# A change to a kernel

A Trainium2 kernel in raw Bass. Each change is traced through the code before it is run; then its result is given, and at the end why.

## The inputs

From the reference program:

~~~python
kernel_name = 'mk_prb_d1_jaxref_r8_e9d5bd'
_drawn_inputs = setup_inputs
def setup_inputs(seed: int=0):
    np.random.seed(seed)
    _w = jnp.asarray
    def _L0_attn_setup():
        import jax, jax.numpy as jnp
        import numpy as np
        EMB, KDIM, B, S = (128, 64, 8, 256)
        key = jax.random.key(seed)
        kx, kq, kk, kv1, kv2 = jax.random.split(key, 5)
        def xavier(k, shape):
            fan_in, fan_out = shape
            lim = (6.0 / (fan_in + fan_out)) ** 0.5
            return jax.random.uniform(k, shape, jnp.float32, -lim, lim)
        return {'x': jax.random.normal(kx, (B, S, EMB), jnp.float32), 'w_q': xavier(kq, (EMB, KDIM)), 'w_k': xavier(kk, (EMB, KDIM)), 'w_v1': xavier(kv1, (EMB, KDIM)), 'w_v2': xavier(kv2, (KDIM, EMB))}
    _L0_attn_in = _L0_attn_setup()
    def _L0_ffn_setup():
        import jax, jax.numpy as jnp
        import numpy as np
        E = 16
        H = 128
        F = 256
        TOP_K = 1
        B, S = (2, 128)
        key = jax.random.key(seed)
        ks = jax.random.split(key, 7)
        s = 0.02
        return {'hidden_states': jax.random.normal(ks[0], (B, S, H), jnp.float32), 'w_router': jax.random.normal(ks[1], (E, H), jnp.float32) * s, 'gate_up_proj': jax.random.normal(ks[2], (E, H, 2 * F), jnp.float32) * s, 'down_proj': jax.random.normal(ks[3], (E, F, H), jnp.float32) * s, 'w_gate': jax.random.normal(ks[4], (F, H), jnp.float32) * s, 'w_up': jax.random.normal(ks[5], (F, H), jnp.float32) * s, 'w_down': jax.random.normal(ks[6], (H, F), jnp.float32) * s}
    _L0_ffn_in = _L0_ffn_setup()
    _d = {'L0_attn_x': _L0_attn_in['x'], 'L0_attn_w_q': _L0_attn_in['w_q'], 'L0_attn_w_k': _L0_attn_in['w_k'], 'L0_attn_w_v1': _L0_attn_in['w_v1'], 'L0_attn_w_v2': _L0_attn_in['w_v2'], 'L0_ffn_w_router': _L0_ffn_in['w_router'], 'L0_ffn_gate_up_proj': _L0_ffn_in['gate_up_proj'], 'L0_ffn_down_proj': _L0_ffn_in['down_proj'], 'L0_ffn_w_gate': _L0_ffn_in['w_gate'], 'L0_ffn_w_up': _L0_ffn_in['w_up'], 'L0_ffn_w_down': _L0_ffn_in['w_down']}
    _x0 = _d['L0_attn_x']
    _d['L0_attn_x'] = jax.random.normal(jax.random.fold_in(jax.random.key(seed), 1), (4, 1024, 128), dtype=_x0.dtype)
    del _x0
    return _d
def setup_inputs(seed=0):
    import zlib
    import numpy as np
    out = dict(_drawn_inputs(seed))
    spreads = {}
    factors = {'L0_ffn_w_router': 8.0,
     'L0_ffn_gate_up_proj': 8.0,
     'L0_ffn_down_proj': 8.0,
     'L0_ffn_w_gate': 6.961,
     'L0_ffn_w_up': 6.905,
     'L0_ffn_w_down': 6.879}
    for name, (base, spread) in spreads.items():
        noise = np.random.default_rng([zlib.crc32(name.encode()), seed]).standard_normal(out[name].shape)
        drawn = base * np.exp(spread * noise) if base else spread * noise
        out[name] = jnp.asarray(drawn.astype(out[name].dtype))
    for name, factor in factors.items():
        out[name] = (out[name] * factor).astype(out[name].dtype)
    return out
~~~

## The kernel

This version passes the check below. Parts that the changes do not touch are left out, as marked.

~~~python
from contextlib import ExitStack
import numpy as np
import concourse.bass as bass
import concourse.mybir as mybir
from concourse.alu_op_type import AluOpType as ALU
ACT = mybir.ActivationFunctionType
AX = mybir.AxisListType
F32 = mybir.dt.float32
F32R = mybir.dt.float32r
BF16 = mybir.dt.bfloat16
I32 = mybir.dt.int32
U32 = mybir.dt.uint32
U16 = mybir.dt.uint16
P = 128
GT = 4
GC = GT * P
EPS = 1e-5
MASKED = -3.0e38
NO_TOKEN = 1 << 20
def build(nc, x, w_small, w_gate_up, w_down, scratch, out):
    B, S, EMB = x.shape
    NT = B * S // P
    NG = NT // GT
    BT = S // P
    BG = BT // GT
    NE, FE = w_down.shape[1], w_down.shape[2]
    KD = 64
    FC = FE // P
    NS = scratch.shape[0] // P
    NP = NS // 2
    ROW = P + 1
    VR = P + NE
    EB = NE // B
    assert NP % 6 == 0 and NE == 1 << CODE and EMB == P and BG == 2 and FC == 2 and w_gate_up.shape[2] == GC
    V10, QK0 = 0, VR
    GATE0 = QK0 + 2 * KD
    UP0 = GATE0 + FE
    DOWN0 = UP0 + FE
    V20 = DOWN0 + FC * P
    WS = V20 + P
    assert w_small.shape[1] == WS
    STEPS = GT + 2 * GT
    with ExitStack() as ctx:
        top = [(nc.sbuf_base + 31) // 32 * 32]
        def size(shape, dt):
            n = 2 if dt in (BF16, U16) else 4
            for d in shape[1:]:
                n *= d
            return (n + 31) // 32 * 32
        def sb(name, shape, dt=F32):
            t = nc.alloc_sbuf_tensor_at(name, shape, dt, offset=top[0])
            top[0] += size(shape, dt)
            return t
        def overlay(start, parts):
            got = []
            for name, shape, dt in parts:
                got.append(nc.alloc_sbuf_tensor_at(name, shape, dt, offset=start))
                start += size(shape, dt)
            return got, start
        res = sb("res", [P, NT, P])
        rows = sb("rows", [P, NT, ROW])
        qk_all = sb("qk_all", [P, NT * P])
        vr_all = sb("vr_all", [P, NT, VR])
        weh = sb("weh", [P, NE, 2 * FE], F32R)
        we_raw = nc.alloc_sbuf_tensor_at("we_raw", [P, NE, 2 * FE], F32, offset=top[0])
        wel = sb("wel", [P, NE, 2 * FE], F32R)
        wed = sb("wed", [P, NE, FE])
        identf = sb("identf", [P, P])
        identb = sb("identb", [P, P], BF16)
        causal = sb("causal", [P, P], BF16)
        before = sb("before", [P, P], BF16)
        onesb = sb("onesb", [P, P], BF16)
        lastf = sb("lastf", [P, NE])
        upto = sb("upto", [P, NE, NE])
        slotno = sb("slotno", [P, NS])
        stats = sb("stats", [P, BT, 6])
        total, mean, diff, sq, m2, both, var, rstd = [sb(f"ln{i}", [P, BT]) for i in range(8)]
        minus_half = sb("minus_half", [P, GT])
        table_use = sb("table_use", [P, 1])
        highest, score = sb("highest", [P, NT]), sb("score", [P, NT])
        onehot = sb("onehot", [P, NT, NE], BF16)
        slot = sb("slot", [P, NT], U32)
        pair_code = sb("pair_code", [1, 2 + NP + 2])
        step_experts = sb("step_experts", [1, NP + 2], U16)
        ids = sb("ids", [P, NS], U32)
        blank = sb("blank", [P, ROW])
        xe = [sb(f"xe{q}", [P, 2, ROW]) for q in range(2)]
        q_raw = sb("q_raw", [P, S])
        q_hl = sb("q_hl", [P, S], F32R)
        k_raw = sb("k_raw", [P, S])
        k_hi, k_lo = sb("k_hi", [P, S], F32R), sb("k_lo", [P, S], F32R)
        negmax, den, rden = sb("negmax", [P, BT]), sb("den", [P, BT]), sb("rden", [P, BT])
        att_start = top[0]
        ws_raw = sb("ws_raw", [P, WS])
        wsh = sb("wsh", [P, DOWN0 - QK0], F32R)
        wsl = sb("wsl", [P, DOWN0 - QK0], F32R)
        a, a_end = overlay(top[0], [(f"xn{u}", [P, GT, P], F32) for u in range(2)]
                           + [(f"xth{u}", [P, GC], F32R) for u in range(2)]
                           + [(f"xtl{u}", [P, GC], F32R) for u in range(2)]
                           + [(f"sg{c}", [P, GC], F32) for c in range(FC)]
                           + [(f"h{c}", [P, GC], F32) for c in range(FC)]
                           + [("hot_eq", [P, BT, NE], F32), ("hot_sel", [P, BT, NE], F32),
                              ("hot_first", [P, BT], F32), ("xt", [P, GC], F32)])
        (xn, xth, xtl, sg, h), (hot_eq, hot_sel, hot_first, xt) = [a[2 * n:2 * n + 2] for n in range(5)], a[10:]
        c, c_end = overlay(att_start, [(f"prob{i}", [P, (i + 1) * P], F32) for i in range(BT)]
                           + [(f"pt{n}", [P, GC], F32) for n in range(2)])
        prob, pt = c[:BT], c[BT:]
        (rt_eq, rt_sel, rt_ranks, rt_small), b_end = overlay(c_end, [
            ("rt_eq", [P, NS, NE], F32), ("rt_sel", [P, NE, NE], F32), ("rt_ranks", [P, NT, NE], F32),
            ("rt_small", [P, 2, NE], F32)])
        rt_counts = rt_eq[:, 0:NT, :]
        d, d_end = overlay(att_start, [(f"xeh{q}", [P, 2, P], F32R) for q in range(2)]
                           + [(f"xel{q}", [P, 2, P], F32R) for q in range(2)]
                           + [(f"esg{q}", [P, 2, FE], F32) for q in range(2)]
                           + [(f"eh{q}", [P, 2, FE], F32) for q in range(2)]
                           + [(f"eht{q}", [P, 2, FC, P], F32) for q in range(2)]
                           + [(f"y{q}", [P, 2, P], F32) for q in range(2)])
        xeh, xel, esg, eh, eht, y = [d[2 * n:2 * n + 2] for n in range(6)]
        assert max(a_end, b_end, d_end) <= nc.sbuf_usable_end, (a_end, b_end, d_end, nc.sbuf_usable_end)
        def psum(name, cols):
            return ctx.enter_context(nc.psum_tensor(name, [P, cols], F32))
        big = [psum(f"big{n}", 2 * GC) for n in range(2)]
        mid = [psum(f"mid{n}", GC) for n in range(2)]
        acc = [psum(f"acc{n}", GC) for n in range(2)]
        def sem(name, n=None):
            if n is None:
                return ctx.enter_context(nc.semaphore(name))
            return [ctx.enter_context(nc.semaphore(f"{name}{i}")) for i in range(n)]
        x_group_loaded = sem("x_group_loaded", 2)
        x_loaded, we_loaded, wed_loaded = sem("x_loaded", B), sem("we_loaded", B), sem("wed_loaded")
        ws_loaded = sem("ws_loaded")
        blanked, scratch_blank = sem("blanked"), sem("scratch_blank")
        const_made, const_step = sem("const_made"), sem("const_step")
        ws_split, ws_hi = sem("ws_split"), sem("ws_hi")
        v12_done, v12_kept = sem("v12_done"), sem("v12_kept")
        ln_step, var_ready, rstd_ready = sem("ln_step"), sem("var_ready"), sem("rstd_ready")
        xn_ready, rows_kept, xt_done = sem("xn_ready", 2), sem("rows_kept", 2), sem("xt_done", 2)
        xt_kept = sem("xt_kept", 2)
        xth_ready, xtl_ready = sem("xth_ready", 2), sem("xtl_ready", 2)
        vr_done, vr_kept = sem("vr_done", 2), sem("vr_kept", 2)
        qk_done, qk_kept = sem("qk_done", 2), sem("qk_kept", 2)
        gu_done, sg_ready, h_ready = sem("gu_done", 2), sem("sg_ready", 2), sem("h_ready", 2)
        ffn_done, shared_added = sem("ffn_done"), sem("shared_added", 2)
        top_ready, tanh_ready, score_ready = sem("top_ready"), sem("tanh_ready"), sem("score_ready")
        hot_step, onehot_ready = sem("hot_step"), sem("onehot_ready")
        weh_ready, wel_ready = sem("weh_ready"), sem("wel_ready")
        rt_step, ranked, ranks_kept = sem("rt_step"), sem("ranked"), sem("ranks_kept")
        slots_ready, experts_ready = sem("slots_ready"), sem("experts_ready")
        row_sent = sem("row_sent")
        raw_ready, q_hi_ready, q_lo_ready = sem("raw_ready"), sem("q_hi_ready"), sem("q_lo_ready")
        k_hi_ready, k_lo_ready = sem("k_hi_ready"), sem("k_lo_ready")
        s_done, max_ready, exp_done = sem("s_done"), sem("max_ready"), sem("exp_done")
        pt_done, pt_ready, pv_done = sem("pt_done"), sem("pt_ready"), sem("pv_done")
        rden_ready, att_added, out_written = sem("rden_ready"), sem("att_added", 2), sem("out_written")
        xe_loaded, ids_kept = sem("xe_loaded", 2), sem("ids_kept")
        xet_done, xeh_ready, xel_ready = sem("xet_done"), sem("xeh_ready"), sem("xel_ready")
        egu_done, esg_ready, eh_ready = sem("egu_done"), sem("esg_ready"), sem("eh_ready")
        eht_done, eht_ready = sem("eht_done"), sem("eht_ready")
        ey_done, y_ready, y_added = sem("ey_done"), sem("y_ready"), sem("y_added", 2)
        primed = [ffn_done, *xt_done, *rows_kept, *h_ready, *shared_added, *vr_kept, *qk_kept, s_done, k_lo_ready,
                  pv_done, pt_done, rden_ready, exp_done, pt_ready, *att_added]
        out_rows = out.rearrange("b s e -> (b s) e")
        out_tiles = out_rows.rearrange("(t p) e -> p t e", p=P)
        x_tiles = x.rearrange("b (t p) e -> p (b t) e", p=P)
        block = ctx.enter_context(nc.Block())
        def flat(ap):
            return ap.rearrange("p a b -> p (a b)")
        def spread(ap, n):
            return ap[:, :, None].to_broadcast([ap.shape[0], ap.shape[1], n])
        def repeat(ap, n):
            return ap[:, None, :].to_broadcast([ap.shape[0], n, ap.shape[1]])
        def phase_a(eng, step):
            step(0, True)
            with eng.Fori(1, B - 1) as b:
                step(b, True)
            step(B - 1, False)
        def phase_c(eng, first_half, second_half, routing=None):
            first_half(0, True)
            if routing:
                routing()
            with eng.Fori(1, B) as b:
                second_half(b - 1, b)
                first_half(b, False)
            second_half(B - 1, None)
        def phase_d(eng, step):
            for p in range(4):
                step(p, p % 2)
            with eng.Fori(0, (NP - 6) // 6) as i:
                for k in range(6):
                    step(6 * i + 4 + k, k % 2, True)
            for p in range(NP - 2, NP + 2):
                step(p, p % 2)
        def live(p, loop):
            return loop or 0 <= p < NP
        def used(p):
            return 1 if isinstance(p, int) and p == NP - 1 else 2
        @block.sync
        def _(sp):
            def load_x(b):
                sp.dma_start(res[:, b * BT:(b + 1) * BT, :], x_tiles[:, b * BT:(b + 1) * BT, :]
                             ).then_inc(x_loaded[b], 16)
            def load_x_group(u):
                t = slice(u * GT, (u + 1) * GT)
                sp.dma_start(res[:, t, :], x_tiles[:, t, :]).then_inc(x_group_loaded[u], 16)
            for u in range(2):
                load_x_group(u)
            sp.dma_start(ws_raw[:, :], w_small).then_inc(ws_loaded, 16)
            load_x(1)
            for b in range(B):
                if b >= 2:
                    load_x(b)
                e = slice(b * EB, (b + 1) * EB)
                sp.dma_start(we_raw[:, e, :], w_gate_up[:, e, :]).then_inc(we_loaded[b], 16)
            sp.wait_ge(blanked, 2)
            sp.dma_start(scratch.rearrange("(t p) r -> p t r", p=P),
                         blank[:, None, :].to_broadcast([P, NS, ROW])).then_inc(scratch_blank, 16)
            sp.dma_start(wed[:, :, :], w_down).then_inc(wed_loaded, 16)
            def load_raw(col):
                for half in range(2):
                    at_half = slice(half * KD, (half + 1) * KD)
                    sp.dma_start(q_raw[at_half, :], qk_all[0:KD, bass.ds(col, S)]).then_inc(raw_ready, 16)
                    sp.dma_start(k_raw[at_half, :], qk_all[KD:P, bass.ds(col, S)]
                                 ).then_inc(raw_ready, 16)
            def store(t):
                sp.dma_start(out_tiles[:, bass.ds(t, GT), :], res[:, bass.ds(t, GT), :]).then_inc(out_written, 16)
            for u in range(2):
                sp.wait_ge(qk_kept[u], FIRST + 1)
            load_raw(0)
            for u in range(2):
                sp.wait_ge(qk_kept[u], FIRST + B)
            sp.wait_ge(q_lo_ready, 2)
            sp.wait_ge(k_lo_ready, FIRST + 2)
            load_raw(S)
            with sp.Fori(1, B - 1) as b:
                col = sp.snap((b + 1) * S)
                out_tile = [sp.snap((b - 1) * BT + g * GT) for g in range(BG)]
                sp.wait_ge(att_added[0], FIRST + b)
                store(out_tile[0])
                sp.wait_ge(k_lo_ready, FIRST + 2 * b + 2)
                load_raw(col)
                sp.wait_ge(att_added[1], FIRST + b)
                store(out_tile[1])
            for g in range(BG):
                sp.wait_ge(att_added[g], FIRST + B - 1)
                store((B - 2) * BT + g * GT)
            sp.wait_ge(row_sent, 16 * NT)
            def load_rows(first_slot, q):
                sp.dma_start(xe[q][:, :, :],
                             scratch[bass.ds(first_slot, 2 * P), :].rearrange("(v p) r -> p v r", p=P)
                             ).then_inc(xe_loaded[q], 16)
            def store_last(g):
                sp.wait_ge(att_added[g], FIRST + B)
                store((B - 1) * BT + g * GT)
            for p in range(4):
                if p >= 2:
                    sp.wait_ge(xet_done, p - 1)
                    sp.wait_ge(ids_kept, p - 1)
                load_rows(p * 2 * P, p % 2)
                if p == 1:
                    store_last(0)
            store_last(1)
            with sp.Fori(2, NP // 2) as i:
                first_slot = [sp.snap((2 * i + q) * 2 * P) for q in range(2)]
                used = [sp.snap(2 * i + q - 1) for q in range(2)]
                for q in range(2):
                    sp.wait_ge(xet_done, used[q])
                    sp.wait_ge(ids_kept, used[q])
                    load_rows(first_slot[q], q)
            sp.wait_ge(out_written, 16 * B * BG)
            sp.wait_ge(scratch_blank, 16)
            for q in range(2):
                sp.wait_ge(y_added[q], 16 * (NP - q))
        @block.gpsimd
        def _(pool):
            for s in primed:
                pool.sem_inc(s, FIRST)
            pool.memset(identf[:, :], 0.0).then_inc(const_step, 1)
            pool.memset(minus_half[:, :], -0.5).then_inc(const_made, 1)
            pool.wait_ge(const_step, 1)
            pool.affine_select(out=identf[:, :], in_=identf[:, :], compare_op=ALU.not_equal, fill=1.0, base=0,
                               pattern=[[-1, P]], channel_multiplier=1).then_inc(const_made, 1)
            def rsqrt(b, u):
                first_batch = isinstance(b, int) and b == 0
                t = slice(u * GT, (u + 1) * GT)
                if first_batch or u == 0:
                    pool.wait_ge(var_ready, u + 1 if first_batch else b + 2)
                pool.tensor_tensor(rstd[:, t], var[:, t], minus_half[:, :], ALU.pow).then_inc(rstd_ready, 1)
            pool.wait_ge(const_made, 2)
            rsqrt(0, 0)
            pool.memset(blank[:, 0:P], 0.0).then_inc(blanked, 1)
            pool.memset(pair_code[:, :], 0.0).then_inc(const_made, 1)
            pool.memset(blank[:, P:ROW].bitcast(I32), NO_TOKEN).then_inc(blanked, 1)
            rsqrt(0, 1)
            pool.memset(identb[:, :], 0.0).then_inc(const_step, 1)
            pool.memset(causal[:, :], 0.0).then_inc(const_step, 1)
            pool.memset(before[:, :], 1.0).then_inc(const_step, 1)
            pool.memset(upto[:, :, :], 1.0).then_inc(const_step, 1)
            pool.memset(onesb[:, :], 1.0).then_inc(const_made, 1)
            pool.wait_ge(const_step, 5)
            pool.affine_select(out=identb[:, :], in_=identb[:, :], compare_op=ALU.not_equal, fill=1.0, base=0,
                               pattern=[[-1, P]], channel_multiplier=1).then_inc(const_made, 1)
            pool.affine_select(out=causal[:, :], in_=causal[:, :], compare_op=ALU.is_ge, fill=MASKED, base=0,
                               pattern=[[-1, P]], channel_multiplier=1).then_inc(const_made, 1)
            pool.affine_select(out=before[:, :], in_=before[:, :], compare_op=ALU.is_gt, fill=0.0, base=0,
                               pattern=[[1, P]], channel_multiplier=-1).then_inc(const_made, 1)
            pool.affine_select(out=upto[:, :, :], in_=upto[:, :, :], compare_op=ALU.is_ge, fill=0.0, base=0,
                               pattern=[[1, NE], [-1, NE]], channel_multiplier=0).then_inc(const_made, 1)
            pool.iota(lastf[:, :], pattern=[[-1, NE]], base=NE, channel_multiplier=0,
                      allow_small_or_imprecise_dtypes=True).then_inc(const_made, 1)
            pool.iota(slotno[:, :], pattern=[[1, NS]], base=0, channel_multiplier=0,
                      allow_small_or_imprecise_dtypes=True).then_inc(const_made, 1)
            pool.iota(rows[:, :, P].bitcast(I32), pattern=[[P, NT]], base=0, channel_multiplier=1
                      ).then_inc(const_made, 1)
            def scaled_rows(b, u):
                t = bass.ds((2 * b + u) * GT, GT)
                pool.wait_ge(score_ready, 2 * b + u + 1)
                pool.tensor_tensor(rows[:, t, 0:P], xn[u][:, :, :], spread(score[:, t], P), ALU.mult
                                   ).then_inc(rows_kept[u], 1)
            def weights_lo(b, k):
                e = EB * b + k
                pool.wait_ge(weh_ready, e + 1)
                pool.tensor_tensor(flat(wel[:, bass.ds(e, 1), :]), flat(we_raw[:, bass.ds(e, 1), :]),
                                   flat(weh[:, bass.ds(e, 1), :]).bitcast(F32), ALU.subtract
                                   ).then_inc(wel_ready, 1)
            def step(b, more):
                scaled_rows(b, 0)
                if more:
                    for u in range(2):
                        rsqrt(b + 1, u)
                weights_lo(b, 0)
                scaled_rows(b, 1)
                for k in range(1, EB):
                    weights_lo(b, k)
            phase_a(pool, step)
            step_no = [0]
            def done(ins):
                step_no[0] += 1
                ins.then_inc(rt_step, 1)
                pool.wait_ge(rt_step, step_no[0])
            def sum_to_first(part, n):
                while n > 1:
                    n //= 2
                    done(pool.tensor_tensor(part(0, n), part(0, n), part(n, 2 * n), ALU.add))
            def sums_up_to(tiles_counts):
                s = 1
                while s < NT:
                    v = tiles_counts.rearrange("p (k s) e -> p k s e", s=2 * s)
                    done(pool.tensor_tensor(v[:, :, 2 * s - 1, :], v[:, :, 2 * s - 1, :], v[:, :, s - 1, :], ALU.add))
                    s *= 2
                s //= 4
                while s:
                    v = tiles_counts.rearrange("p (k s) e -> p k s e", s=2 * s)
                    done(pool.tensor_tensor(v[:, 1:, s - 1, :], v[:, 1:, s - 1, :], v[:, :-1, 2 * s - 1, :], ALU.add))
                    s //= 2
            counts, upto_tiles, over = rt_counts[:, NT - 1, :], rt_sel[:, :, 0], rt_eq[0:1, :, 0]
            tiles, start = (rt_small[:, i, :] for i in range(2))
            pool.wait_ge(ranks_kept, 2)
            sums_up_to(rt_counts)
            done(pool.tensor_scalar(tiles, counts, 1.0 / P, 0.5 - 0.5 / P, ALU.mult, ALU.add))
            done(pool.tensor_scalar(tiles, tiles, ROUND, None, ALU.add))
            done(pool.tensor_scalar(tiles, tiles, -ROUND, None, ALU.add))
            done(pool.tensor_tensor(rt_sel[:, :, :], upto[:, :, :], repeat(tiles, NE), ALU.mult))
            sum_to_first(lambda a, b: rt_sel[:, :, a:b], NE)
            done(pool.tensor_tensor(start, upto_tiles, tiles, ALU.subtract))
            done(pool.tensor_scalar(start, start, float(P), None, ALU.mult))
            done(pool.tensor_tensor(rt_ranks[:, 1:, :], rt_ranks[:, 1:, :], rt_counts[:, :-1, :], ALU.add))
            done(pool.tensor_tensor(rt_ranks[:, :, :], rt_ranks[:, :, :], repeat(start, NT), ALU.add))
            done(pool.tensor_tensor(rt_ranks[:, :, :], rt_ranks[:, :, :], onehot[:, :, :], ALU.mult))
            sum_to_first(lambda a, b: rt_ranks[:, :, a:b], NE)
            pool.tensor_copy(slot[:, :], rt_ranks[:, :, 0]).then_inc(slots_ready, 1)
            done(pool.tensor_tensor(rt_eq[0:1, :, :], spread(slotno[0:1, :], NE), repeat(upto_tiles[0:1, :], NS),
                                    ALU.subtract))
            done(pool.tensor_scalar(rt_eq[0:1, :, :], rt_eq[0:1, :, :], 0.0, None, ALU.is_ge))
            sum_to_first(lambda a, b: rt_eq[0:1, :, a:b], NE)
            done(pool.tensor_scalar(over, over, float(NE - 1), None, ALU.min))
            pairs = over.rearrange("p (n v) -> p n v", v=2)
            code = pair_code[:, 2:2 + NP]
            done(pool.tensor_scalar(code, pairs[:, :, 1], float(1 << CODE), None, ALU.mult))
            done(pool.tensor_tensor(code, code, pairs[:, :, 0], ALU.add))
            both = rt_eq[0:1, 0:NP + 2, 1]
            done(pool.tensor_scalar(both, pair_code[:, 0:NP + 2], float(1 << 2 * CODE), None, ALU.mult))
            done(pool.tensor_tensor(both, both, pair_code[:, 2:NP + 4], ALU.add))
            pool.tensor_copy(step_experts[:, :], both).then_inc(experts_ready, 1)
            pool.wait_ge(slots_ready, 1)
            pool.wait_ge(scratch_blank, 16)
            for u in range(2):
                pool.wait_ge(rows_kept[u], FIRST + B)
            for t in range(NT):
                pool.indirect_dma_start(scratch, bass.IndirectOffsetOnAxis(ap=slot[:, t:t + 1], axis=0),
                                        rows[:, t, :], None).then_inc(row_sent, 16)
            for p in range(-AHEAD, NP):
                if p + AHEAD < NP:
                    load = p + AHEAD
                    pool.wait_ge(xe_loaded[load % 2], 16 * (load // 2 + 1))
                    pool.tensor_copy(ids[:, 2 * load:2 * load + 2], xe[load % 2][:, :, P].bitcast(U32)
                                     ).then_inc(ids_kept, 1)
                if p == 0:
                    pool.wait_ge(out_written, 16 * B * BG)
                if p >= 0:
                    pool.wait_ge(ids_kept, p + 1)
                    pool.wait_ge(y_ready, p + 1)
                    for t in range(2 * p, 2 * p + used(p)):
                        pool.indirect_dma_start(out_rows, bass.IndirectOffsetOnAxis(ap=ids[:, t:t + 1], axis=0),
                                                y[p % 2][:, t % 2, :], None, bounds_check=NT * P - 1,
                                                oob_is_err=False, compute_op=ALU.add
                                                ).then_inc(y_added[p % 2], 16)
        @block.vector
        def _(dve):
            mean_e, m2_e, mean_o, m2_o = (stats[:, :, i] for i in (1, 2, 4, 5))
            def ln_tiles(b, u):
                if u is None:
                    return slice(0, BT), b * (BT + 6) + 6
                return slice(u * GT, (u + 1) * GT), u * (GT + 6)
            def statistics(b, tiles):
                if not (isinstance(b, int) and b == 0):
                    dve.wait_ge(rstd_ready, 2 * b)
                for t in tiles:
                    dve.bn_stats(stats[:, t, :], flat(res[:, bass.ds(b * BT + t, 1), :])
                                 ).then_inc(ln_step, 1)
            def statistics_2(b, u=None):
                t, n0 = ln_tiles(b, u)
                dve.wait_ge(ln_step, n0 + (BT if u is None else GT))
                dve.tensor_tensor(total[:, t], mean_e[:, t], mean_o[:, t], ALU.add).then_inc(ln_step, 1)
                dve.tensor_tensor(diff[:, t], mean_e[:, t], mean_o[:, t], ALU.subtract).then_inc(ln_step, 1)
                dve.tensor_tensor(m2[:, t], m2_e[:, t], m2_o[:, t], ALU.add).then_inc(ln_step, 1)
            def statistics_3(b, u=None):
                t, n0 = ln_tiles(b, u)
                dve.wait_ge(ln_step, n0 + (BT if u is None else GT) + 3)
                if u is None:
                    dve.wait_ge(xn_ready[1], b * GT)
                dve.tensor_scalar(mean[:, t], total[:, t], 0.5, None, ALU.mult).then_inc(ln_step, 1)
                dve.tensor_tensor(sq[:, t], diff[:, t], diff[:, t], ALU.mult).then_inc(ln_step, 1)
            def statistics_4(b, u=None):
                t, n0 = ln_tiles(b, u)
                dve.wait_ge(ln_step, n0 + (BT if u is None else GT) + 5)
                dve.scalar_tensor_tensor(out=both[:, t], in0=sq[:, t], scalar=P / 4, in1=m2[:, t], op0=ALU.mult,
                                         op1=ALU.add).then_inc(ln_step, 1)
            def statistics_5(b, u=None):
                t, n0 = ln_tiles(b, u)
                dve.wait_ge(ln_step, n0 + (BT if u is None else GT) + 6)
                dve.tensor_scalar(var[:, t], both[:, t], 1.0 / P, EPS, ALU.mult, ALU.add).then_inc(var_ready, 1)
            def normalize(b, u):
                t0 = (2 * b + u) * GT
                dve.wait_ge(xt_done[u], FIRST + b)
                dve.wait_ge(rows_kept[u], FIRST + b)
                dve.wait_ge(rstd_ready, 2 * b + u + 1)
                for t in range(GT):
                    dve.tensor_scalar(xn[u][:, t, :], flat(res[:, bass.ds(t0 + t, 1), :]),
                                      mean[:, u * GT + t:u * GT + t + 1], rstd[:, u * GT + t:u * GT + t + 1],
                                      ALU.subtract, ALU.mult).then_inc(xn_ready[u], 1)
            def xt_lo(b, u):
                dve.wait_ge(xth_ready[u], b + 1)
                dve.tensor_tensor(xtl[u][:, :], xt[:, :], xth[u][:, :].bitcast(F32), ALU.subtract
                                  ).then_inc(xtl_ready[u], 1)
            def hidden(b, u, c):
                g = 2 * b + u
                dve.wait_ge(sg_ready[c], g + 1)
                dve.wait_ge(ffn_done, FIRST + g)
                dve.tensor_tensor(h[c][:, :], sg[c][:, :], big[c][:, GC:2 * GC], ALU.mult).then_inc(h_ready[c], 1)
            def add_shared(b, u):
                g = 2 * b + u
                dve.wait_ge(ffn_done, FIRST + g + 1)
                r = flat(res[:, bass.ds(g * GT, GT), :])
                dve.tensor_tensor(r, acc[u][:, :], r, ALU.add).then_inc(shared_added[u], 1)
            def top_logit(b, u):
                g = 2 * b + u
                dve.wait_ge(vr_kept[u], FIRST + 2 * b + 2)
                dve.tensor_reduce(highest[:, bass.ds(g * GT, GT)], vr_all[:, bass.ds(g * GT, GT), P:VR], AX.X,
                                  ALU.max).then_inc(top_ready, 1)
            def to_score(b, u):
                s = score[:, bass.ds((2 * b + u) * GT, GT)]
                dve.wait_ge(tanh_ready, 2 * b + u + 1)
                dve.tensor_scalar(s, s, 0.5, 0.5, ALU.mult, ALU.add).then_inc(score_ready, 1)
            def choose(b, part):
                t = bass.ds(b * BT, BT)
                eq, sel, first = hot_eq[:, :, :], hot_sel[:, :, :], hot_first[:, :]
                if part == 0:
                    dve.wait_ge(top_ready, 2 * b + 2)
                    dve.tensor_tensor(eq, vr_all[:, t, P:VR], spread(highest[:, t], NE), ALU.is_equal
                                      ).then_inc(hot_step, 1)
                if part == 1:
                    dve.wait_ge(hot_step, 3 * b + 1)
                    dve.tensor_tensor(sel, eq, repeat(lastf[:, :], BT), ALU.mult).then_inc(hot_step, 1)
                if part == 2:
                    dve.wait_ge(hot_step, 3 * b + 2)
                    dve.tensor_reduce(first, sel, AX.X, ALU.max).then_inc(hot_step, 1)
                if part == 3:
                    dve.wait_ge(hot_step, 3 * b + 3)
                    dve.tensor_tensor(onehot[:, t, :], sel, spread(first, NE), ALU.is_equal
                                      ).then_inc(onehot_ready, 1)
            def group_statistics(u):
                dve.wait_ge(x_group_loaded[u], 16)
                statistics(0, range(u * GT, (u + 1) * GT))
                for part in (statistics_2, statistics_3, statistics_4, statistics_5):
                    part(0, u)
            for u in range(2):
                group_statistics(u)
            normalize(0, 0)
            dve.wait_ge(ws_hi, 1)
            dve.tensor_tensor(wsl[:, :], ws_raw[:, QK0:DOWN0], wsh[:, :].bitcast(F32), ALU.subtract
                              ).then_inc(ws_split, 1)
            xt_lo(0, 0)
            dve.wait_ge(x_loaded[1], 16)
            dve.wait_ge(const_made, CONSTS)
            def step(b, more):
                if not (isinstance(b, int) and b == 0):
                    add_shared(b - 1, 1)
                else:
                    normalize(0, 1)
                top_logit(b, 0)
                if more:
                    statistics(b + 1, range(BT // 2))
                hidden(b, 0, 0)
                if more:
                    statistics(b + 1, range(BT // 2, BT - 2))
                xt_lo(b, 1)
                to_score(b, 0)
                hidden(b, 0, 1)
                if more:
                    statistics(b + 1, range(BT - 2, BT))
                    for part in (statistics_2, statistics_3, statistics_4, statistics_5):
                        part(b + 1)
                top_logit(b, 1)
                if not more:
                    split_q_lo(0, 0)
                    split_k(0, 0)
                add_shared(b, 0)
                to_score(b, 1)
                if more:
                    normalize(b + 1, 0)
                choose(b, 0)
                hidden(b, 1, 0)
                choose(b, 1)
                if more:
                    xt_lo(b + 1, 0)
                choose(b, 2)
                if more:
                    hidden(b, 1, 1)
                    choose(b, 3)
                else:
                    choose(b, 3)
                    hidden(b, 1, 1)
                if more:
                    normalize(b + 1, 1)
                if isinstance(b, int) and b == 0:
                    for n in range(2, B):
                        dve.wait_ge(x_loaded[n], 16)
            def split_q_lo(b, half):
                cols = slice(half * S // 2, (half + 1) * S // 2)
                dve.wait_ge(q_hi_ready, 2 * b + half + 1)
                dve.scalar_tensor_tensor(out=q_hl[KD:P, cols], in0=q_raw[KD:P, cols], scalar=float(KD) ** -0.5,
                                         in1=q_hl[KD:P, cols].bitcast(F32), op0=ALU.mult, op1=ALU.subtract
                                         ).then_inc(q_lo_ready, 1)
            def split_k(b, half):
                cols = slice(half * S // 2, (half + 1) * S // 2)
                dve.wait_ge(raw_ready, 64 * b + 64)
                dve.wait_ge(s_done, FIRST + b * BT)
                dve.tensor_copy(k_hi[:, cols], k_raw[:, cols]).then_inc(k_hi_ready, 1)
                dve.wait_ge(k_hi_ready, 2 * b + half + 1)
                dve.tensor_tensor(k_lo[:, cols], k_raw[:, cols], k_hi[:, cols].bitcast(F32), ALU.subtract
                                  ).then_inc(k_lo_ready, 1)
            phase_a(dve, step)
            def row_max(b, i):
                dve.wait_ge(s_done, FIRST + b * BT + i + 1)
                dve.tensor_reduce(negmax[:, i:i + 1], big[i % 2][:, 0:(i + 1) * P], AX.X, ALU.max,
                                  negate=True).then_inc(max_ready, 1)
            def sums(b):
                dve.wait_ge(exp_done, FIRST + b * BT + BT)
                for g in range(BG):
                    dve.wait_ge(att_added[g], FIRST + b)
                dve.reciprocal(rden[:, :], den[:, :]).then_inc(rden_ready, 1)
            def add_attention(b, g):
                dve.wait_ge(rden_ready, FIRST + b + 1)
                dve.wait_ge(pv_done, FIRST + b * STEPS + (STEPS if g else GT))
                for t in range(GT):
                    r = flat(res[:, bass.ds(b * BT + g * GT + t, 1), :])
                    last = dve.scalar_tensor_tensor(
                        out=r, in0=acc[g][:, t * P:(t + 1) * P], scalar=rden[:, g * GT + t:g * GT + t + 1],
                        in1=r, op0=ALU.mult, op1=ALU.add)
                last.then_inc(att_added[g], 1)
            def first_half(b, first):
                if first:
                    for i in range(BT - 2):
                        row_max(b, i)
                        if i == 1:
                            split_k(0, 1)
                            split_q_lo(0, 1)
                            add_shared(B - 1, 1)
                row_max(b, BT - 2)
                row_max(b, BT - 1)
                if not first:
                    add_attention(b - 1, 1)
# ... lines 593 to 622 left out
            def rows_lo(p, q):
                dve.wait_ge(xeh_ready, p + 1)
                n = used(p)
                dve.tensor_tensor(flat(xel[q][:, 0:n, :]), mid[0][:, 0:n * P],
                                  flat(xeh[q][:, 0:n, :]).bitcast(F32), ALU.subtract).then_inc(xel_ready, 1)
# ... lines 628 to 632 left out
        def _(act):
            def keep_xt(b, u):
                act.wait_ge(xt_done[u], FIRST + b + 1)
                if not (isinstance(b, int) and b == 0 and u == 0):
                    act.wait_ge(vr_done[1 - u], b + u)
                    act.wait_ge(xtl_ready[1 - u], b + u)
                act.copy(xt[:, :], acc[u][:, :]).then_inc(xt_kept[u], 1)
                act.wait_ge(xt_kept[u], b + 1)
                act.wait_ge(gu_done[1], 2 * b + u - 1) if not (isinstance(b, int) and b == 0) else None
                act.copy(xth[u][:, :], xt[:, :]).then_inc(xth_ready[u], 1)
            def keep(b, u):
                g = 2 * b + u
                act.wait_ge(vr_done[u], b + 1)
                act.copy(vr_all[:, bass.ds(g * GT, GT - 1), :],
                         mid[0][:, 0:(GT - 1) * VR].rearrange("p (t n) -> p t n", n=VR)).then_inc(vr_kept[u], 1)
                act.copy(flat(vr_all[:, bass.ds(g * GT + GT - 1, 1), :]), acc[u][:, 0:VR]).then_inc(vr_kept[u], 1)
                act.wait_ge(qk_done[u], b + 1)
                act.copy(qk_all[:, bass.ds(g * GC, GC)], mid[1][:, :]).then_inc(qk_kept[u], 1)
            def gate(b, u, c):
                g = 2 * b + u
                act.wait_ge(gu_done[c], g + 1)
                act.wait_ge(h_ready[c], FIRST + g)
                act.activation(sg[c][:, :], big[c][:, 0:GC], ACT.Silu).then_inc(sg_ready[c], 1)
            def score_tanh(b, u):
                t = bass.ds((2 * b + u) * GT, GT)
                act.wait_ge(top_ready, 2 * b + u + 1)
                act.activation(score[:, t], highest[:, t], ACT.Tanh, scale=0.5).then_inc(tanh_ready, 1)
            def weights_hi(b, k):
                e = EB * b + k
                act.copy(flat(weh[:, bass.ds(e, 1), :]), flat(we_raw[:, bass.ds(e, 1), :])).then_inc(weh_ready, 1)
# ... lines 663 to 686 left out
            def split_q_hi(b, half):
                cols = slice(half * S // 2, (half + 1) * S // 2)
                act.wait_ge(raw_ready, 64 * b + 64)
                act.wait_ge(s_done, FIRST + b * BT)
                act.mul(q_hl[:, cols], q_raw[:, cols], float(KD) ** -0.5).then_inc(q_hi_ready, 1)
            def load_table(function):
                act.activation(table_use[:, :], minus_half[:, 0:1], function)
# ... lines 694 to 701 left out
            def exp(b, i):
                act.wait_ge(max_ready, b * BT + i + 1)
                if not (isinstance(b, int) and b == 0):
                    act.wait_ge(pt_done, FIRST + (b - 1) * STEPS + (i if i < GT else GT + i) + 1)
                act.wait_ge(rden_ready, FIRST + b)
                act.activation(prob[i][:, 0:(i + 1) * P], big[i % 2][:, 0:(i + 1) * P], ACT.Exp,
                               bias=negmax[:, i:i + 1], accum_out=den[:, i:i + 1]).then_inc(exp_done, 1)
            def keep_pt(b, n):
                _, c0 = block_of(n)
                act.wait_ge(pt_done, FIRST + b * STEPS + n + 1)
                act.wait_ge(pv_done, FIRST + b * STEPS + max(n - 1, 0))
                act.copy(pt[n % 2][:, c0:GC], mid[n % 2][:, c0:GC]).then_inc(pt_ready, 1)
            def first_half(b, first):
                if first:
# ... lines 716 to 722 left out
                    for n in range(2):
                        act.wait_ge(ranked, 1)
                        act.copy(flat((rt_ranks, rt_counts)[n][:, :, :]), mid[n][:, 0:NT * NE]
                                 ).then_inc(ranks_kept, 1)
                    exp(b, 3)
# ... lines 728 to 741 left out
            def second_half(b, following):
                if following is not None:
                    split_q_hi(following, 0)
                else:
                    load_table(ACT.Silu)
                for n in range(GT + 1, STEPS):
                    keep_pt(b, n)
                    if following is not None and n > GT + 1:
                        exp(following, n - GT - 2)
                        if n == GT + 2:
                            split_q_hi(following, 1)
# ... lines 753 to 767 left out
            def rows_hi(p, q):
                act.wait_ge(xet_done, p + 1)
                n = used(p)
                act.copy(flat(xeh[q][:, 0:n, :]), mid[0][:, 0:n * P]).then_inc(xeh_ready, 1)
# ... lines 772 to 775 left out
        def _(pe):
            def product(dst, weights, moving):
                (wh, wl), (mh, ml) = weights, moving
                pe.matmul(dst, wh, mh, start=True, stop=False)
                pe.matmul(dst, wh, ml, start=False, stop=False)
                return pe.matmul(dst, wl, mh, start=False, stop=True)
            def small(a0, a1):
                return wsh[:, a0 - QK0:a1 - QK0], wsl[:, a0 - QK0:a1 - QK0]
            def warm_up(n):
                for _ in range(n):
                    pe.transpose(mid[0][:, 0:P], identf[:, :], identf[:, :])
            def transpose_x(b, u):
                pe.wait_ge(shared_added[u], FIRST + b)
                for t in range(GT):
                    pe.wait_ge(xn_ready[u], b * GT + t + 1)
                    last = pe.transpose(acc[u][:, t * P:(t + 1) * P], xn[u][:, t, :], identf[:, :])
                last.then_inc(xt_done[u], 1)
            def project_x(b, u):
                pe.wait_ge(xt_kept[u], b + 1)
                pe.wait_ge(vr_kept[1 - u], FIRST + 2 * (b + u))
                for t in range(GT):
                    dst = mid[0][:, t * VR:(t + 1) * VR] if t < GT - 1 else acc[u][:, 0:VR]
                    last = pe.matmul(dst, xt[:, t * P:(t + 1) * P], ws_raw[:, 0:VR], start=True, stop=True)
                last.then_inc(vr_done[u], 1)
                if isinstance(b, int) and b == 0 and u == 0:
                    pe.wait_ge(ws_split, 1)
                pe.wait_ge(xtl_ready[u], b + 1)
                pe.wait_ge(qk_kept[1 - u], FIRST + b + u)
                product(mid[1][:, :], small(QK0, QK0 + P), (xth[u][:, :], xtl[u][:, :])).then_inc(qk_done[u], 1)
            def gate_up(b, u, c):
                pe.wait_ge(h_ready[c], FIRST + 2 * b + u)
                for n, w0 in enumerate((GATE0, UP0)):
                    last = product(big[c][:, n * GC:(n + 1) * GC], small(w0 + c * P, w0 + (c + 1) * P),
                                   (xth[u][:, :], xtl[u][:, :]))
                last.then_inc(gu_done[c], 1)
            def down(b, u):
                pe.wait_ge(vr_kept[u], FIRST + 2 * b + 2)
                for c in range(FC):
                    pe.wait_ge(h_ready[c], FIRST + 2 * b + u + 1)
                for t in range(GT):
                    for c in range(FC):
                        cols = slice(t * P, (t + 1) * P)
                        last = pe.matmul(acc[u][:, cols], h[c][:, cols],
                                         ws_raw[:, DOWN0 + c * P:DOWN0 + (c + 1) * P], start=c == 0,
                                         stop=c == FC - 1)
                last.then_inc(ffn_done, 1)
# ... lines 822 to 843 left out
            def rank():
                pe.wait_ge(const_made, CONSTS)
                pe.wait_ge(onehot_ready, B)
                pe.matmul(mid[0][:, 0:NT * NE], before[:, :], flat(onehot[:, :, :]), start=True, stop=True)
                pe.matmul(mid[1][:, 0:NT * NE], onesb[:, :], flat(onehot[:, :, :]), start=True, stop=True
                          ).then_inc(ranked, 1)
            def transpose_rows(p, q):
                pe.wait_ge(xe_loaded[q], 8 * (p - q) + 16)
                pe.wait_ge(xel_ready, p)
                for v in range(used(p)):
                    last = pe.transpose(mid[0][:, v * P:(v + 1) * P], xe[q][:, v, 0:P], identf[:, :])
                last.then_inc(xet_done, 1)
# ... lines 856 to 871 left out
            def transposes(b, n):
                kb, c0 = block_of(n)
                g = 0 if n < GT else 1
                pe.wait_ge(exp_done, FIRST + b * BT + (g + 1) * GT)
                pe.wait_ge(pt_ready, FIRST + b * STEPS + max(n - 1, 0))
                for r in range(c0 // P, GT):
                    last = pe.transpose(mid[n % 2][:, r * P:(r + 1) * P],
                                        prob[g * GT + r][:, kb * P:(kb + 1) * P], identf[:, :])
                last.then_inc(pt_done, 1)
            def weigh(b, n):
                kb, c0 = block_of(n)
                g = 0 if n < GT else 1
                if kb == 0:
                    pe.wait_ge(att_added[g], FIRST + b)
                pe.wait_ge(pt_ready, FIRST + b * STEPS + n + 1)
                v = flat(vr_all[:, bass.ds(b * BT + kb, 1), 0:P])
                for r in range(c0 // P, GT):
                    cols = slice(r * P, (r + 1) * P)
                    last = pe.matmul(acc[g][:, cols], pt[n % 2][:, cols], v, start=kb == 0 and r == 0,
                                     stop=True, skip_group_check=True)
                last.then_inc(pv_done, 1)
# ... lines 893 to 916 left out
            def second_half(b, following):
                for n in range(GT, STEPS):
                    if n + 1 < STEPS:
                        transposes(b, n + 1)
                    if following is None and n == STEPS - 2:
                        pe.wait_ge(pt_ready, FIRST + b * STEPS + n + 1)
                        transpose_rows(0, 0)
                    if following is not None and n > GT + 1:
                        scores(following, n - GT - 1)
                    weigh(b, n)
                    if following is not None and n == GT + 1:
                        scores(following, 0)
# ... lines 929 to 931 left out
            def experts(p, q):
                if q == 0:
                    word[0] = pe.value_load(words[0:1, bass.ds(p // 2, 1)])
                e = [pe.snap((word[0] >> (4 * q + n) * CODE) & (NE - 1)) for n in range(4)]
                return e[:2], e[2:]
            def gate_up(p, q, v, e, loop):
                if v == 0:
                    pe.wait_ge(xel_ready, p + 1)
                    pe.wait_ge(eh_ready, p - 1 if loop else max(p - 1, 0))
                w = [flat(m[:, bass.ds(e[v], 1), :]) for m in (weh, wel)]
                product(big[q][:, v * GC:(v + 1) * GC], (xeh[q][:, v, :], xel[q][:, v, :]), w
                        ).then_inc(egu_done, 1)
            def transpose_hidden(p, q):
                pe.wait_ge(eh_ready, p + 1)
                pe.wait_ge(eht_ready, p)
                for v in range(used(p)):
                    for c in range(FC):
                        n = v * FC + c
                        last = pe.transpose(mid[1][:, n * P:(n + 1) * P], eh[q][:, v, c * P:(c + 1) * P],
                                            identf[:, :])
                last.then_inc(eht_done, 1)
            def down(p, q, e):
                pe.wait_ge(eht_ready, p + 1)
                pe.wait_ge(y_ready, p)
                if isinstance(p, int) and p < 2:
                    pe.wait_ge(att_added[q], FIRST + B)
                for v in range(used(p)):
                    for c in range(FC):
                        last = pe.matmul(acc[q][:, v * P:(v + 1) * P], eht[q][:, v, c, :],
                                         flat(wed[:, bass.ds(e[v], 1), c * P:(c + 1) * P]), start=c == 0,
                                         stop=c == FC - 1)
                last.then_inc(ey_done, 1)
            def step(p, q, loop=False):
                e, e_before = experts(p, q)
                if live(p, loop):
                    for v in range(used(p)):
                        gate_up(p, q, v, e, loop)
                if live(p - 2, loop):
                    down(p - 2, q, e_before)
                if live(p - 1, loop):
                    transpose_hidden(p - 1, 1 - q)
                if live(p + 2, loop):
                    transpose_rows(p + 2, q)
# ... lines 975 to 979 left out
CONSTS = 11
ROUND = float(1 << 23)
CODE = 4
AHEAD = 4
FIRST = 1
def block_of(n):
    kb = n if n < GT else n - GT
    return kb, (kb if n < GT else max(kb - GT, 0)) * P
def kernel(L0_attn_x, L0_attn_w_q, L0_attn_w_k, L0_attn_w_v1, L0_attn_w_v2, L0_ffn_w_router,
# ... lines 989 to 992 left out
    F = L0_ffn_w_down.shape[1]
    E = L0_ffn_down_proj.shape[0]
# ... lines 995 to 1006 left out
    args = [nc.dram_tensor(n, a.shape, F32, kind="ExternalInput").ap() for n, a in arrays.items()]
    scratch = nc.dram_tensor("scratch", (slot_tiles * P, P + 1), F32, kind="Internal").ap()
    out = nc.dram_tensor("out", x.shape, F32, kind="ExternalOutput").ap()
# ... lines 1010 to 1012 left out
~~~

## The check

Each version is built for the chip and then run in the instruction-level simulator with its race detector on. The run must end, and the outputs must be finite and agree with the reference within bounds. A version can fail by a data race, a semaphore race, a deadlock, NaN or inf, wrong values, a read of memory that it has not written, or a refusal by the build. The simulator fills memory that was never written with NaN and refuses most reads of bytes that still belong to an earlier tile. The race detector takes semaphore waits and drains, with what follows from them, as order. Queue order serves between TensorE's matmuls and transposes, except in the row-tile case below; on another engine it does not order a compute instruction's write after an earlier compute instruction's read, whatever the distance. It also counts as data races, when nothing orders them, two engines on one PSUM bank and 32-partition quadrant, reads included; two matmuls from different row tiles of one tiling mode into one bank and quadrant; and two Pool instructions in which different Q7 cores both read or both write the same 16 partitions, the cores being counted from each operand's start partition. A wait on an engine's compute instruction covers its earlier compute instructions. Most reads of SBUF or PSUM bytes last written under another tensor's name are refused, padding included.

## Change 1, to the kernel above

~~~diff
--- before.py
+++ after.py
@@ -386,6 +386,8 @@
             for u in range(2):
                 pool.wait_ge(rows_kept[u], FIRST + B)
             for t in range(NT):
+                if t >= 2:
+                    pool.wait_ge(row_sent, 16 * (t - 1))
                 pool.indirect_dma_start(scratch, bass.IndirectOffsetOnAxis(ap=slot[:, t:t + 1], axis=0),
                                         rows[:, t, :], None).then_inc(row_sent, 16)
             for p in range(-AHEAD, NP):
~~~

### Trace

1. The diff has one hunk, in the gpsimd block, inside `for t in range(NT):`. For `t >= 2` it adds `pool.wait_ge(row_sent, 16 * (t - 1))` ahead of the indirect scatter of tile `t`. It touches only semaphore `row_sent`, which becomes waited on by Pool as well as by SP. No buffer, bank, shape or index changes.

2. Sizes: `x` is (4, 1024, 128), so B=4, S=1024 and NT = 4096/128 = 32. The loop is unrolled Python, t = 0..31, and gains 30 waits with thresholds 16, 32, ..., 480.

3. Who increments `row_sent`? Only the scatter, `.then_inc(row_sent, 16)`, 32 times, to a final 512. It is not in `primed`, so it starts at 0 with no FIRST offset. Thresholds therefore carry no bias: `16 * (t - 1)` means t-1 transfers' worth of increments.

4. Can the waits hang? At t=2, transfers 0 and 1 are issued, so the count can reach 32 and the threshold is 16. At t=16, sixteen transfers are issued, the count can reach 256 and the threshold is 240. At t=31, 496 is reachable and 480 is asked. Each threshold lies below what is already issued, and those transfers wait on nothing after issue. SP's `sp.wait_ge(row_sent, 16 * NT)` still asks 512 and gets it. Nothing upstream depends on Pool running past this loop without pause: `slots_ready`, `scratch_blank` and `rows_kept` are waited on before it. The hang suspicion closes on the thresholds.

5. Does each new wait name one definite set of increments? At t=2, the Pool queue has issued transfer 0 (no wait), transfer 1 (no wait), then waits for 16. Both transfers are in flight and both add to `row_sent`. The Trainium skill's page "DMA: Bandwidth & Descriptors" says a transfer's 16 is made of separate +1 writes from up to 16 engines that finish independently. It also says that two transfers in flight on one semaphore let a wait pass before the earlier one has landed. So 16 may come from all of transfer 0, from all of transfer 1, or from eight of each.

6. Could an earlier wait fix the order of the two? For t=2 there is none: transfers 0 and 1 follow one another with only a queue between them. The same page states that nothing orders transfers across engines, and that sharing a queue does not order their writes. Queue order therefore does not settle which increments satisfy the wait.

7. A middle trip, t=16: before the wait, 0..15 are issued. The previous wait (t=15) asked 224 = 14 transfers' worth, with 15 issued at that time. Now 240 is asked with 256 possible, so one whole transfer's worth is slack, and it may be missing from any transfer still in flight. The ambiguity renews on each trip. On the last, t=31, 480 of 496 is asked, with the same slack of 16.

8. Do comparable waits in the printed code have slack over transfers in flight? `raw_ready` is waited at `64 * b + 64`, the full sum of four transfers, and the next `load_raw` waits for `k_lo_ready` first. `x_group_loaded`, `x_loaded` and `we_loaded` have a semaphore per transfer. `out_written` is waited at the full `16 * B * BG`; `y_added[q]` is waited at the end at its full total. `xe_loaded[q]` has a reload only after `ids_kept` and `xet_done`, both of which follow the previous load. SP's `16 * NT` is also a full total. The new waits are the only printed ones that ask for part of what is in flight.

9. Do the data need the new wait? Scatter `t` reads `rows[:, t, :]` and `slot[:, t:t+1]`, both settled by `rows_kept` and `slots_ready`, and writes slots meant to be distinct. Readers of `scratch` wait for 512, which needs every transfer whole. So no values change and no data race arises from the hunk: the wait is only a throttle. That does not clear the ambiguity, since the check counts a wait that different increments can meet as a fault in itself.

10. Operand legality: `wait_ge` on Pool with a Python integer has the form of the waits beside it. No space changes. The left-out parts belong to other engines' blocks and the kernel wrapper; the verdict does not rest on them.

11. Weighing: deadlock, wrong values and data races close in steps 4 and 9. The remaining fault stands on every schedule and is met at t=2: a wait for 16 with two 16-increment transfers unordered in flight. The forecast is a semaphore race on `row_sent`; the residual doubt is whether the detector treats transfers on one Pool queue as completing in order.

Verdict before the run: it fails with a semaphore race (chance of passing: 8 in 100).

### Result

The version failed with a semaphore race.

~~~text
SemaphoreRace: Pool (I-550) waits for semaphore $164 row_sent >= 16, which can be met by Pool (I-544) (incremented it to 16) and also by Pool (I-547) (incremented it to 32): on hardware the wait may pass after either.
~~~

## Trying a fix

Steps 5 and 6 found this fault: Pool's wait I-550 for `row_sent >= 16` can be met by I-544 or I-547, the scatters of tiles 0 and 1. Here each scatter in flight gets its own semaphore; two by parity keep the limit of two, and SP waits for both totals.

~~~diff
--- before.py
+++ after.py
@@ -147,5 +147,5 @@
         rt_step, ranked, ranks_kept = sem("rt_step"), sem("ranked"), sem("ranks_kept")
         slots_ready, experts_ready = sem("slots_ready"), sem("experts_ready")
-        row_sent = sem("row_sent")
+        row_sent = sem("row_sent", 2)
         raw_ready, q_hi_ready, q_lo_ready = sem("raw_ready"), sem("q_hi_ready"), sem("q_lo_ready")
         k_hi_ready, k_lo_ready = sem("k_hi_ready"), sem("k_lo_ready")
@@ -244,5 +244,6 @@
                 sp.wait_ge(att_added[g], FIRST + B - 1)
                 store((B - 2) * BT + g * GT)
-            sp.wait_ge(row_sent, 16 * NT)
+            for u in range(2):
+                sp.wait_ge(row_sent[u], 8 * NT)
             def load_rows(first_slot, q):
                 sp.dma_start(xe[q][:, :, :],
@@ -388,7 +389,7 @@
             for t in range(NT):
                 if t >= 2:
-                    pool.wait_ge(row_sent, 16 * (t - 1))
+                    pool.wait_ge(row_sent[t % 2], 16 * (t // 2))
                 pool.indirect_dma_start(scratch, bass.IndirectOffsetOnAxis(ap=slot[:, t:t + 1], axis=0),
-                                        rows[:, t, :], None).then_inc(row_sent, 16)
+                                        rows[:, t, :], None).then_inc(row_sent[t % 2], 16)
             for p in range(-AHEAD, NP):
                 if p + AHEAD < NP:
~~~

Before scatter `t`, its parity has exactly `t // 2` scatters issued, and the wait asks for all of them, so only scatter `t - 2` can complete the count. At most two scatters are in flight, as change 1 wanted. Each parity ends at 16 * 16 = 256, which is `8 * NT`, so SP cannot hang. One more semaphore follows number 164, well short of 256 by the printed declarations. A left-out use of `row_sent` is the small remaining risk. Chance of passing: 95 in 100.

The patched version passed the check.

The pass confirms that two semaphores by parity, with SP waiting for 256 on each, satisfy the check; the patched version was not run on a chip. The patch cures the fault and holds at most two scatters in flight. The single count did not ensure that limit, since the 16 increments it left out could be missing from several transfers. It gives up one freedom: completion of scatter `t - 1` can no longer stand in for that of `t - 2`. The pass also bears out that no left-out use of `row_sent` broke. The printed code shows no other place to mend.

## Why change 1 failed

The message shows a wait that different increments can meet. Among DMAs that each add 16, an increment that a wait does not count is safe only if it is ordered after the wait or after the increments that the wait counted; that of scatter 1 is ordered after neither. It agrees with the Trainium skill's DMA page on two transfers in flight sharing one semaphore. Before the change, the scatters' increments were safe because the only wait was SP's, for the full 512.

By the code, a chip would not be harmed (not run): the wait only throttles, and the readers of `scratch` wait for all 512.

The trace in hindsight. Steps 5 and 6 decided it, and step 7 holds when recounted: 240 asked of 256 at t=16, 480 of 496 at t=31. The full totals in step 8 hold too. Step 9's view of the wait as a throttle matches the code. The doubt left in step 11, whether transfers on one Pool queue count as completing in order, is settled: the message treats either as able to meet the wait. The patched version's pass agrees with these steps. No step rested on left-out lines.

To carry over. When a throttle is added to a stream of DMAs, check that every increment a wait does not count is ordered after the wait or after the increments that it counts. A wait for everything so far issued on its semaphore, with later transfers issued after the wait, meets this. If an uncounted transfer may be in flight together with a counted one, give each in-flight slot its own semaphore.
